# A change to a kernel

A Trainium2 kernel in raw Bass for eight cores. Each change is traced through the code before it is run; then its result is given, and at the end why.

## The inputs

From the reference program:

~~~python
kernel_name = 'mk_decoder_preln_d1_seqx_r4_973a48'
~~~

The reference program's inputs, by name, type and shape, before any split over the cores:

~~~text
x: float32 [8, 512, 256]
ctx_1024: float32 [8, 512, 256]
L0_attn_W_in: float32 [768, 256]
L0_attn_W_out: float32 [256, 256]
L0_attn_f_w1: float32 [2, 64, 1]
L0_attn_f_b1: float32 [2, 64]
L0_attn_f_w2: float32 [2, 256, 64]
L0_attn_f_b2: float32 [2, 256]
L0_xattn_ifgate_w: float32 [16, 768]
L0_xattn_ifgate_b: float32 [16]
L0_xattn_outnorm_w: float32 [256]
L0_ffn_W1: float32 [1024, 256]
L0_ffn_b1: float32 [1024]
L0_ffn_W2: float32 [256, 1024]
L0_ffn_b2: float32 [256]
~~~

## The kernel

This version passes the check below. Parts that the changes do not touch are left out, as marked.

~~~python
from contextlib import ExitStack
import numpy as np
from concourse import mybir
F32 = mybir.dt.float32
F32R = mybir.dt.float32r
BF16 = mybir.dt.bfloat16
ALU = mybir.AluOpType
ACT = mybir.ActivationFunctionType
AX_X = mybir.AxisListType.X
P = 128
CORES = 8
L, D = 512, 256
NT = L // P
KT = D // P
HALF = L // 2
ORDER, HID = 2, 64
NFFT = 2 * L
FJ = 4
WORKED = (1, 0, 2, 3)
MATS = 12
NS = 2 * FJ
FC = NS * P
LN_EPS = 1e-5
NH, DH = 8, 32
# ... lines 25 to 33 left out
FF = 1024
# ... lines 35 to 64 left out
def transform_tables():
    slot = np.arange(FJ * P)
    k = np.where(slot < P, 4 * slot, np.where(slot < HALF, 4 * (slot - P) + 2, 2 * (slot - HALF) + 1)).astype(np.float64)
    k_sin = k.copy()
    k_sin[0] = NFFT // 2
    n = np.arange(HALF) + 0.5
    waves = [np.cos(2 * np.pi / NFFT * np.outer(n, k)), np.sin(2 * np.pi / NFFT * np.outer(n, k_sin))]
    parts = [[(w[:P] + w[:P - 1:-1]) / 2, (w[:P] - w[:P - 1:-1]) / 2] for w in waves]
    mats = [(parts[cs][s], j) for j in range(FJ) for cs in range(2) for s in second_folds(j, cs)]
    fwd = np.stack([m[:, j * P:(j + 1) * P] for m, j in mats], axis=1)
    w = np.full(FJ * P, 2.0 / NFFT)
    w[0] = 1.0 / NFFT
    inv = np.stack([(m * w)[:, j * P:(j + 1) * P].T for m, j in mats], axis=1)
    m = np.arange(HALF)
    hc = np.cos(2 * np.pi / NFFT * np.outer(m, k))
    hs = np.sin(2 * np.pi / NFFT * np.outer(m, k))
    nyq = np.cos(np.pi * m)[:, None]
    sums = np.concatenate([hc[:, :HALF], hs[:, HALF:], nyq, 0 * nyq], axis=1)
    hs[:, 0] = 0.0
# ... lines 84 to 92 stand in the diff
    fwd, inv, sums, diffs, fsum = transform_tables()
    line = np.linspace(0.0, 1.0, L, dtype=np.float32)
    time = np.zeros((P, 11), np.float32)
    for i in range(2):
        m = np.arange(i * P, (i + 1) * P)
        time[:, 2 * i] = line[m]
        time[:, 2 * i + 1] = line[np.minimum(L - m, L - 1)]
    time[:, 4] = line[HALF]
    time[1:, 5], time[1:, 6] = 1.0, -1.0
    time[0, 7:11] = 1.0, -1.0, 1.0, 0.0
    s, t = np.arange(P)[:, None], np.arange(P)[None, :]
    mask = np.tile(np.where(s <= t, 0.0, NEG), (1, 2)).astype(np.float32)
    causal = (s <= t).astype(np.float32)
    head = np.arange(P)[:, None] // DH == np.arange(GV)[None, :] // V1
    heads = (head / np.sqrt(DH)).astype(np.float32)
    pick = np.zeros((P, NH, 2, P), np.float32)
# ... lines 109 to 113 left out
class Own:
    def __init__(self, eng, sem):
        self.eng, self.sem, self.n = eng, sem, 0
    def mark(self, ins):
        self.n += 1
        ins.then_inc(self.sem, 1)
    def then(self, ins):
        self.mark(ins)
        self.eng.wait_ge(self.sem, self.n)
def decoder_layer(nc, t_in, c_in, out):
    main = ExitStack()
    with main:
        def put(stack, name, shape, dt=F32):
            return stack.enter_context(nc.sbuf_tensor(name, shape, dt))
        def sb(name, shape, dt=F32):
            return put(main, name, shape, dt)
        def sem(name):
            return main.enter_context(nc.semaphore(name))
        bank = [main.enter_context(nc.psum_tensor(f"bank{i}", [P, 512], F32)) for i in range(8)]
# ... lines 133 to 135 left out
        rb = sb("rb", [P, NT, D])
        ob = sb("ob", [P, NT, D])
# ... lines 138 to 146 left out
        awake = sb("awake", [P, L], BF16)
        onesrow = sb("onesrow", [NH, L])
# ... lines 149 to 152 left out
        gb = sb("gb", [1, 2 * NH])
        gain = sb("gain", [P, D])
        gain1 = sb("gain1", [P, D])
        b1c = sb("b1c", [P, FT])
        b2c = sb("b2c", [P, D])
        w1n = sb("w1n", [P, KT * FF])
# ... lines 159 to 165 stand in the diff
        ctx = sb("ctx", [P, NT, D])
        k_t = sb("k_t", [P, KT, L])
        k_z = sb("k_z", [P, HT, KT, L])
        cv = sb("cv", [P, NT, NH, V1])
        mx2 = sb("mx2", [P, L], F32R)
        pick = sb("pick", [P, NH, 2, P], F32R)
        aw2 = sb("aw2", [P, 2, P], F32R)
        mask = sb("mask", [P, HALF], BF16)
# ... lines 174 to 181 stand in the diff
        xn_t = put(pa, "xn_t", [P, KT, L])
        xf = put(pa, "xf", [P, 2, KT, 2, P])
        xff = put(pa, "xff", [P, 2, KT, 2, P])
        vg = put(pa, "vg", [P, 2, 2, 2, D])
        vf2 = put(pa, "vf2", [P, 2, 2, D])
        g2 = put(pa, "g2", [P, KT, L])
        eo = put(pa, "eo", [P, 2, 2, D])
        minus = put(pa, "minus", [P, 2, D])
        ypm = vf2
        v2 = put(pa, "v2", [P, KT, L])
        pw = ExitStack()
        time = put(pw, "time", [P, 11])
        midway = put(pw, "midway", [P, 2])
# ... lines 195 to 197 left out
        sums = put(pw, "sums", [P, 2, L + 2])
        diffs = put(pw, "diffs", [P, 2, L])
# ... lines 200 to 229 left out
        pmat = put(pb, "pmat", [P, NH, L])
# ... lines 231 to 238 left out
        x3h = put(pc, "x3h", [P, KT, L], F32R)
        x3l = put(pc, "x3l", [P, KT, L], F32R)
        ff = put(pc, "ff", [P, 4, HALF])
        ffh = put(pc, "ffh", [P, 4, HALF], F32R)
        ffl = put(pc, "ffl", [P, 4, HALF], F32R)
        pc.close()
        own_v, own_p = sem("own_v"), sem("own_p")
        s_ldx = [sem(f"s_ldx{i}") for i in range(2)]
        s_ldf, s_ldsum, s_lddif, s_ldw2, s_win, s_fwd, s_inv, s_wout = (sem(n) for n in (
# ... lines 248 to 254 stand in the diff
            "s_midp", "s_mid", "s_fs", "s_fsa", "s_fsv", "s_filt", "s_filta"))
        s_var, s_rstd = sem("s_var"), sem("s_rstd")
        s_xn, s_tp, s_xt, s_xtv, s_xf = sem("s_xn"), sem("s_tp"), sem("s_xt"), sem("s_xtv"), sem("s_xf")
        s_vp, s_va, s_vv = sem("s_vp"), sem("s_va"), sem("s_vv")
        s_f, s_m, s_fu, s_specc, s_specs, s_first, s_b = (sem(n) for n in (
            "s_f", "s_m", "s_fu", "s_specc", "s_specs", "s_first", "s_b"))
        s_e1, s_e2 = sem("s_e1"), sem("s_e2")
        s_gm, s_gmp, s_vsum, s_v1 = sem("s_gm"), sem("s_gmp"), sem("s_vsum"), sem("s_v1")
        s_g2p, s_g2 = sem("s_g2p"), sem("s_g2")
        s_minus, s_eo, s_v2, s_v2p, s_op, s_res = (sem(n) for n in ("s_minus", "s_eo", "s_v2", "s_v2p", "s_op", "s_res"))
        s_gathered = sem("s_gathered")
        s_qs, s_qp, s_qr, s_qa, s_qc, s_quant = (sem(n) for n in ("s_qs", "s_qp", "s_qr", "s_qa", "s_qc", "s_quant"))
        s_qn, s_qtp, s_qt, s_qtv, s_gp, s_th = (sem(n) for n in ("s_qn", "s_qtp", "s_qt", "s_qtv", "s_gp", "s_th"))
        s_fabs, s_fexp, s_fln, s_gi, s_lsg, s_rowi, s_rowf = (sem(n) for n in (
            "s_fabs", "s_fexp", "s_fln", "s_gi", "s_lsg", "s_rowi", "s_rowf"))
        s_sc, s_sca, s_scv, s_scm, s_aw, s_awh, s_mx, s_ms, s_split, s_aw0 = (sem(n) for n in (
            "s_sc", "s_sca", "s_scv", "s_scm", "s_aw", "s_awh", "s_mx", "s_ms", "s_split", "s_aw0"))
        s_ek, s_ent, s_en, s_vs, s_st, s_bd, s_ip, s_in = (sem(n) for n in (
            "s_ek", "s_ent", "s_en", "s_vs", "s_st", "s_bd", "s_ip", "s_in"))
        s_dx, s_ed, s_pm, s_pmp, s_pv, s_num, s_numa, s_sq, s_ng = (sem(n) for n in (
            "s_dx", "s_ed", "s_pm", "s_pmp", "s_pv", "s_num", "s_numa", "s_sq", "s_ng"))
        s_rms, s_rln, s_rf, s_rb = sem("s_rms"), sem("s_rln"), sem("s_rf"), sem("s_rb")
        s_x3, s_xp, s_xh, s_xl, s_fp, s_fr, s_flp, s_fl, s_fo, s_ob = (sem(n) for n in (
# ... lines 278 to 291 left out
        def weighed(n):
            i, h = n // TWINS, 2 * (n % TWINS)
            two, hs = slice(i * HALF, (i + 1) * HALF), slice(h, h + 2)
            return pmat[:, hs, two], sc[:, hs, two], edec[:, hs]
        @block.sync
        def _(sp):
            sp.dma_start(fwb[:].rearrange("p a n -> p (a n)"), t_in["f_wb"].partition_broadcast(P)).then_inc(s_ldf, 16)
            sp.dma_start(time[:], c_in["time"]).then_inc(s_ldf, 16)
            sp.dma_start(sums[:], c_in["sums"]).then_inc(s_ldsum, 16)
            x = t_in["x"].rearrange("(i t p) d -> i p t d", i=2, p=P)
# ... lines 302 to 311 stand in the diff
            sp.dma_start(w1n[:].rearrange("p (k n) -> p k n", k=KT),
                         t_in["w1_t"].rearrange("(k p) n -> p k n", p=P)).then_inc(s_w1, 16)
            sp.dma_start(w2n[:].rearrange("p (f n) -> p f n", f=FT),
                         t_in["w2_t"].rearrange("(f p) n -> p f n", p=P)).then_inc(s_w2, 16)
            sp.dma_start(wout[:], t_in["w_out_t"].rearrange("(k p) n -> p k n", p=P)).then_inc(s_wout, 16)
            sp.dma_start(wg[:], t_in["gate_t"].rearrange("(k p) n -> p k n", p=P)).then_inc(s_gate, 16)
            sp.dma_start(gb[:], t_in["gate_b"].unsqueeze(0)).then_inc(s_gate, 16)
            sp.dma_start(k_t[:], t_in["ctx_t"].rearrange("(k p) t -> p k t", p=P)).then_inc(s_keys, 16)
            sp.wait_ge(s_kzero, 1)
            for j in range(HT):
                rows = slice(j * DH, (j + 1) * DH)
                sp.dma_start(k_z[rows, j], t_in["ctx_t"].rearrange("(k p) t -> p k t", p=P)[rows]).then_inc(s_keys, 16)
            sp.dma_start(ctx[:], t_in["ctx"].rearrange("(t p) d -> p t d", p=P)).then_inc(s_ctx, 16)
            sp.dma_start(causal[:], c_in["causal"]).then_inc(s_causal, 16)
            sp.dma_start(heads[:], c_in["heads"]).then_inc(s_late, 16)
            sp.dma_start(gain[:], t_in["norm_w"].partition_broadcast(P)).then_inc(s_late, 16)
            sp.dma_start(b2c[:], t_in["b2"].partition_broadcast(P)).then_inc(s_late, 16)
            sp.dma_start(b1c[:], t_in["b1"].rearrange("(f p) -> p f", p=P),
                         allow_slow_non_contiguous=True).then_inc(s_late, 16)
            for i, tiles in enumerate(RESULTS):
                sp.wait_ge(s_ob, i + 1)
                sp.dma_start(out.rearrange("(t p) d -> p t d", p=P)[:, tiles], ob[:, tiles]).then_inc(s_out, 16)
            sp.wait_ge(s_out, 16 * len(RESULTS))
# ... lines 335 to 341 stand in the diff
            own.then(pool.memset(half[:], -0.5))
            pool.memset(rounder[:], -ROUND)
            pool.memset(ones[:], 1.0)
            def inverse_root(n, i, two):
                pool.wait_ge(s_var, n)
# ... lines 347 to 350 left out
                    pool.wait_ge(s_b, g - 1)
                m = prod[:, g % 2]
                pool.tensor_tensor(spec[:, g % 2, 0], m[:, 0], m[:, 1], ALU.subtract).then_inc(s_specc, 1)
            inverse_root(1, 0, slice(0, 2))
            inverse_root(2, 0, slice(2, 4))
# ... lines 356 to 361 stand in the diff
            pool.tensor_tensor(wkv[:], wg[:, KT:2 * KT], wg[:, 2 * KT:3 * KT], ALU.add).then_inc(s_wkv, 1)
            pool.wait_ge(s_gm, 1)
            pool.tensor_tensor(gm[:, 2], eo[:, 0], vg[:, 1, 1], ALU.mult).then_inc(s_gmp, 1)
            pool.wait_ge(s_gmp, 1)
            pool.wait_ge(s_gm, 2)
            pool.tensor_tensor(eo[:, 0], gm[:, 0], gm[:, 1], ALU.add).then_inc(s_vsum, 1)
            pool.memset(cv[:, :, :, DH:V1], 1.0)
            for j in range(FJ):
                spectrum(FJ + j)
            pool.wait_ge(s_eo, 3)
            pool.wait_ge(s_g2, KT)
            n, to = conv_tokens(2), gated_tokens(2)
            own.then(pool.tensor_tensor(ypm[:, 1, :, n], eo[:, 0, :, n], eo[:, 1, :, n], ALU.subtract))
            pool.tensor_tensor(v2[:, :, to], ypm[:, 1, :, n], g2[:, :, to], ALU.mult).then_inc(s_v2p, 1)
            inverse_root(3, 1, slice(1, 3))
            inverse_root(4, 1, slice(0, NT, 3))
# ... lines 378 to 380 left out
            pool.tensor_scalar(gain1[:], gain[:], 1.0, None, ALU.add).then_inc(s_gain, 1)
            pool.wait_ge(s_gain, 1)
            def masked(h):
                pool.wait_ge(s_sca, SCALAR_SCORES.index(h) + 1)
                pool.tensor_tensor(sc[:, h].rearrange("p (c t) -> p c t", c=NT), sc[:, h].rearrange("p (c t) -> p c t", c=NT),
                                   causal[:].unsqueeze(1).to_broadcast([P, NT, P]), ALU.mult).then_inc(s_scm, 1)
# ... lines 387 to 396 left out
            pool.tensor_tensor(msum[:], lf[:], mx[:], ALU.add).then_inc(s_ms, 1)
            pool.wait_ge(s_en, 1)
            pool.wait_ge(s_ms, 1)
            def weighted(c):
                i0 = c * (c + 1) // 2
                w = en[:, i0:i0 + c + 1].unsqueeze(3).to_broadcast([P, c + 1, NH, V1])
                pool.tensor_tensor(vs[:, i0:i0 + c + 1], cv[:, 0:c + 1], w, ALU.mult).then_inc(s_vs, 1)
            def weigh_all(n0, n1):
                for n in range(n0, n1):
                    if n in POOL_DECAYS:
# ... lines 407 to 410 left out
                        pool.tensor_tensor(to, score, decay, ALU.mult).then_inc(s_pmp, 1)
# ... lines 412 to 415 left out
            pool.tensor_scalar(floor[:], en[:, PAIRS + NT - 1:NEN], DEN_EPS, None, ALU.add).then_inc(s_floor, 1)
            def gained(i):
# ... lines 418 to 420 left out
                two = slice(2 * i, 2 * i + 2)
                pool.tensor_tensor(ng[:, two], num[:, two, :, 0:DH], gain1[:].rearrange("p (h e) -> p h e", h=NH).unsqueeze(1)
                                   .to_broadcast([P, 2, NH, DH]), ALU.mult).then_inc(s_ng, 1)
            def residual_bias(i):
                two = slice(2 * i, 2 * i + 2)
                pool.tensor_tensor(rb[:, two], res3[:, two], b2c[:].unsqueeze(1).to_broadcast([P, 2, D]), ALU.add).then_inc(s_rb, 1)
            gained(0)
            weigh_all(7, 8)
            inverse_root(5, 2, slice(0, 2))
            gained(1)
            for n in range(POOL_FF):
                pool.wait_ge(s_fr, n + 1)
                pool.tensor_tensor(ffl[:, n % 4], ff[:, n % 4], ffh[:, n % 4].bitcast(F32), ALU.subtract).then_inc(s_flp, 1)
            inverse_root(6, 2, slice(2, 4))
            residual_bias(0)
# ... lines 436 to 441 stand in the diff
            act.wait_ge(s_feat, 2)
            act.activation(feat[:, 2:5], feat[:, 2:5], ACT.Silu).then_inc(s_silu, 1)
# ... lines 444 to 476 stand in the diff
            def second_differences(o):
                for pm in range(2):
                    act.wait_ge((s_b if pm else (s_e1, s_e2)[o]), (o + 1) * FJ if pm else 1)
                    if o == 0:
                        act.activation(minus[:, pm], bank[pm][:, D:2 * D], ACT.Copy).then_inc(s_minus, 1)
                    else:
                        act.activation(minus[:, pm].rearrange("p (k n) -> p k n", k=KT),
                                       bank[4 + pm][:].rearrange("p (k s n) -> p k s n", k=KT, s=2)[:, :, 1],
                                       ACT.Copy).then_inc(s_minus, 1)
            def first_slot(o):
                n = WORKED.index(0)
                g = o * FJ + n
# ... lines 489 to 500 stand in the diff
                act.activation(wn[:], wn[:], ACT.Copy, bias=ROUND, scale=qrec[:, i:i + 1]).then_inc(s_qa, 1)
            def take_off(i, wn, wq):
                act.wait_ge(s_qc, i + 1)
                act.activation(wq[:], wn[:], ACT.Identity, bias=rounder[:]).then_inc(s_quant, 1)
            scale_round(0, w1n)
            first_slot(1)
            second_differences(1)
            scale_round(1, w2n)
            take_off(0, w1n, w1q)
            for i, t in enumerate(UNFOLDED):
                act.wait_ge(s_gathered, i + 1)
                act.activation(res2[:, t], bank[PROJECTED_BANKS[i]][:, 0:D], ACT.Copy).then_inc(s_res, 1)
            for i in range(2):
                act.wait_ge(s_qtp, 2 * i + 1)
                act.activation(q_t[:, 0, i * HALF:(i + 1) * HALF], bank[(6, 4)[i]][:, i * HALF:(i + 1) * HALF], ACT.Copy).then_inc(s_qt, 1)
            act.wait_ge(s_gp, 1)
            act.activation(th[:], bank[3][:, 0:NT * 2 * NH].rearrange("p (c n) -> p c n", c=NT), ACT.Tanh, scale=1.0 / CAP).then_inc(s_th, 1)
            act.preload_act_table_set("natural_log_exp_and_others")
            act.wait_ge(s_fabs, 1)
            act.activation(fexp[:], fabs[:], ACT.Exp, scale=-1.0).then_inc(s_fexp, 1)
            act.wait_ge(s_fexp, 1)
            act.activation(fln[:], fexp[:], ACT.Ln, bias=ones[:, 0:1]).then_inc(s_fln, 1)
            def scores(h):
                act.wait_ge(s_sc, h + 1)
                act.activation(sc[:, h], bank[SCORE_BANKS[h % HT]][:], ACT.Copy, scale=float(DH) ** -0.5).then_inc(s_sca, 1)
            scores(2)
            act.wait_ge(s_aw, 1)
            for c in range(2):
                act.activation(aw2[2 * DH * c:2 * DH * c + NH],
                               aw[:].rearrange("h (i c s) -> h i c s", i=2, c=2)[:, :, c], ACT.Copy).then_inc(s_awh, 1)
# ... lines 531 to 534 left out
            for c in range(NT - 1):
                i0 = c * (c + 1) // 2
                last = act.activation(ek[:, i0:i0 + c + 1].rearrange("h c s -> h (c s)"), aw[:, 0:(c + 1) * P], ACT.Exp,
                                      bias=nmx[:, c:c + 1])
# ... lines 539 to 548 left out
            act.activation(en[:, 0:PAIRS], bank[2][:, 0:PAIRS * NH].rearrange("p (n r) -> p n r", r=NH), ACT.Copy).then_inc(s_en, 1)
            decays(2)
            decays(3)
            for c in range(1, NT):
                act.activation(ek[:, PAIRS + c - 1], mx[:, c * P:(c + 1) * P], ACT.Exp, scale=-1.0,
                               bias=mx[:, c * P - 1:c * P])
            act.wait_ge(s_ms, 1)
            act.activation(ek[:, PAIRS + NT - 1:NEN].rearrange("h c s -> h (c s)"), msum[:], ACT.Exp,
                           scale=-1.0).then_inc(s_ek, 1)
# ... lines 558 to 563 left out
            act.activation(num[:, 0], bank[4][:, 0:HV].rearrange("p (h e) -> p h e", h=NH), ACT.Copy).then_inc(s_numa, 1)
            act.wait_ge(s_numa, 1)
            squares(0, slice(0, 1)).then_inc(s_sq, 1)
            act.wait_ge(s_ent, 2)
            act.activation(en[:, PAIRS:NEN], bank[2][:, PAIRS * NH:NEN * NH].rearrange("p (n r) -> p n r", r=NH),
                           ACT.Copy).then_inc(s_en, 1)
            decays(5)
            def guess(i):
# ... lines 572 to 575 left out
                act.activation(tiny[:, 6, two], tiny[:, 5, two], ACT.Exp, scale=-0.5).then_inc(s_rf, 1)
            squares(1, slice(1, 2)).then_inc(s_sq, 1)
# ... lines 578 to 580 left out
            def upper(i):
                two = slice(i * HALF, (i + 1) * HALF)
                for k in range(KT):
                    act.wait_ge(s_xp, 2 * i + k + 1)
                    act.activation(x3h[:, k, two], bank[X3_BANKS[i][k]][:, two], ACT.Copy).then_inc(s_xh, 1)
# ... lines 586 to 588 left out
            squares(3, slice(3, 4)).then_inc(s_sq, 1)
            act.wait_ge(s_late, 64)
            for n in range(FF_STEPS):
# ... lines 592 to 600 left out
                act.activation(ff[:, n % 4], bank[b][:, 0:HALF], ACT.Relu, bias=b1c[:, f:f + 1]).then_inc(s_fr, 1)
        @block.tensor
        def _(pe):
            def stay_awake(n, where):
                for _ in range(n):
                    pe.matmul(bank[where][:], awake[:, 0:P], awake[:], start=True, stop=True)
            pe.wait_ge(s_awake, 1)
            stay_awake(10, 7)
            pe.wait_ge(s_ldsum, 16)
            for i in range(2):
                pe.wait_ge(s_fold, i + 1)
                last = pe.matmul(bank[0][:], fold[:, 0, i], sums[:, i, 0:L], start=(i == 0), stop=(i == 1))
            last.then_inc(s_fs, 1)
            pe.matmul(bank[2][:, 0:2], feat[:, 4], time[:, 7:9], start=True, stop=True).then_inc(s_midp, 1)
            pe.wait_ge(s_lddif, 16)
            for i in range(2):
                pe.matmul(bank[1][:], fold[:, 1, i], diffs[:, i], start=(i == 0), stop=False, skip_group_check=True)
            nyquist = bank[1][:, HALF:HALF + 2]
# ... lines 619 to 628 stand in the diff
                pe.wait_ge(s_xn, t + 1)
                for k in range(KT):
                    last = pe.transpose(bank[3 + k][:, t * P:(t + 1) * P], xn[:, t, k * P:(k + 1) * P], ident[:])
# ... lines 632 to 654 stand in the diff
                    pe.wait_ge(s_fu, g - 1)
                for cs in (1, 0) if o else (0, 1):
                    if o and n == 0:
                        pe.wait_ge(s_v1, 2 - part(j, cs))
                    folds = second_folds(j, cs)
                    for i, u in enumerate(folds):
# ... lines 661 to 663 left out
            def part(j, cs):
                return cs if j < FJ // 2 else 1 - cs
            def backward1(n):
                j = WORKED[n]
                if j == 0:
                    pe.wait_ge(s_first, 1)
                for cs in range(2) if j < FJ // 2 else (1, 0):
                    pe.wait_ge(s_specs if cs else s_specc, n + 1)
                    for i, u in enumerate(second_folds(j, cs)):
                        last = pe.matmul(bank[part(j, cs)][:, u * D:(u + 1) * D], inv[:, matrix(j, cs) + i],
                                         spec[:, n % 2, cs], start=(n == 0), stop=(n == FJ - 1),
                                         skip_group_check=True)
                    if n == FJ - 1 and part(j, cs) == 0:
                        last.then_inc(s_e1, 1)
                last.then_inc(s_b, 1)
            def backward2(n):
# ... lines 680 to 682 left out
                for cs in range(2) if j < FJ // 2 else (1, 0):
                    pe.wait_ge(s_specs if cs else s_specc, FJ + n + 1)
                    folds, m = second_folds(j, cs), matrix(j, cs)
                    for k in range(KT):
                        last = pe.matmul(bank[4 + part(j, cs)][:, k * HALF + folds[0] * P:k * HALF + (folds[-1] + 1) * P],
                                         spec[:, n % 2, cs, k * P:(k + 1) * P],
                                         inv[:, m:m + len(folds)].rearrange("p s a -> p (s a)"),
                                         start=(n == 0 and k == 0), stop=(n == FJ - 1), skip_group_check=True)
                    if n == FJ - 1 and part(j, cs) == 0:
                        last.then_inc(s_e2, 1)
                last.then_inc(s_b, 1)
            def gate2(k):
                for c in range(KT):
                    last = pe.matmul(bank[2 + k][:], win[:, c, 2 * D + k * P:2 * D + (k + 1) * P], xn_t[:, c],
                                     start=(c == 0), stop=(c == KT - 1))
                last.then_inc(s_g2p, 1)
            def magnitude(i, where):
                pe.wait_ge(s_qs, i + 1)
                pe.matmul(bank[where][:, 0:2], ones[:], qsum[:, i:i + 1].to_broadcast([P, 2]), start=True, stop=True).then_inc(s_qp, 1)
            pe.wait_ge(s_va, 2)
            pe.wait_ge(s_vv, 2)
# ... lines 704 to 729 stand in the diff
                    last = pe.matmul(bank[3][:, c * 2 * NH:(c + 1) * 2 * NH], src[:, k, c * P:(c + 1) * P], w[:, k],
# ... lines 731 to 737 stand in the diff
            pe.matmul(bank[3][:, 0:NT * 2 * NH], onesrow[0:1, 0:P], gb[0:1].unsqueeze(1).to_broadcast([1, NT, 2 * NH]),
                      start=True, stop=False, skip_group_check=True)
            gates(False, 0)
            forward(1, 0)
# ... lines 742 to 748 stand in the diff
            forward(1, 3)
            for j in range(1, FJ):
                backward2(j)
            pe.wait_ge(s_wout, 16)
            pe.wait_ge(s_qr, 2)
            pe.wait_ge(s_fu, 2 * FJ)
            for i, t in enumerate(UNFOLDED):
                pe.matmul(bank[PROJECTED_BANKS[i]][:, 0:D], ident[:], res[:, t], start=True, stop=False)
            for i, t in enumerate(UNFOLDED):
                if t == 2:
                    pe.wait_ge(s_v2p, 1)
                else:
                    pe.wait_ge(s_v2, 1 + sum(u != 2 for u in UNFOLDED[:i]))
# ... lines 762 to 766 left out
            for i, t in enumerate(UNFOLDED):
# ... lines 768 to 789 left out
            def rows(src, where):
# ... lines 791 to 797 left out
            rows(gi, 6).then_inc(s_rowi, 1)
            scores(2)
            pe.wait_ge(s_lsg, 1)
            rows(lsg, 2).then_inc(s_rowf, 1)
# ... lines 802 to 934 left out
        def _(dve):
            own = Own(dve, own_v)
            dve.memset(awake[:], 0.0).then_inc(s_awake, 1)
# ... lines 938 to 950 left out
            def variances(i, tiles):
                dve.tensor_scalar(var[:, i, tiles], mv[:, i, tiles, 1], LN_EPS, None, ALU.add).then_inc(s_var, 1)
# ... lines 953 to 959 left out
            def normalise(n, i, src, dst, done, two):
                dve.wait_ge(s_rstd, n)
                for t in range(NT)[two]:
                    dve.tensor_scalar(dst[:, t], src[:, t], mv[:, i, t, 0:1], rstd[:, i, t:t + 1],
                                      ALU.subtract, ALU.mult).then_inc(done, 1)
            dve.wait_ge(s_silu, 1)
            dve.scalar_tensor_tensor(fold[:, 0, 0], feat[:, 1], time[:, 5:6], feat[:, 0], ALU.mult, ALU.add)
            dve.scalar_tensor_tensor(fold[:, 1, 0], feat[:, 1], time[:, 6:7], feat[:, 0], ALU.mult, ALU.add).then_inc(s_fold, 1)
            dve.wait_ge(s_silu, 2)
            dve.tensor_tensor(fold[:, 0, 1], feat[:, 2], feat[:, 3], ALU.add)
            dve.tensor_tensor(fold[:, 1, 1], feat[:, 2], feat[:, 3], ALU.subtract).then_inc(s_fold, 1)
            for i in range(2):
                dve.wait_ge(s_ldx[i], 16)
# ... lines 973 to 984 stand in the diff
            dve.wait_ge(s_xt, 1)
            for pm, op in enumerate((ALU.add, ALU.subtract)):
                dve.tensor_tensor(xf[:, pm, :, 0], xn_t[:, :, 0:P], xn_t[:, :, L - 1:L - 1 - P:-1], op)
                dve.tensor_tensor(xf[:, pm, :, 1], xn_t[:, :, HALF - 1:P - 1:-1], xn_t[:, :, HALF:HALF + P], op).then_inc(s_xf, 1)
# ... lines 989 to 1017 stand in the diff
                both = bank[6 + g % 2][:].rearrange("p (a d) -> p a d", a=2)
                m = prod[:, g % 2]
                dve.tensor_tensor(m[:, 0:2], both, filt[:, o, j:j + FJ + 1:FJ], ALU.mult).then_inc(s_m, 1)
                dve.tensor_tensor(m[:, 2], xs, filt[:, o, j], ALU.mult)
                dve.tensor_tensor(m[:, 3], xc, filt[:, o, FJ + j], ALU.mult).then_inc(s_fu, 1)
# ... lines 1023 to 1025 left out
                dve.tensor_tensor(spec[:, g % 2, 1], m[:, 2], m[:, 3], ALU.add).then_inc(s_specs, 1)
            def scale(i, where):
                dve.wait_ge(s_qp, i + 1)
                own.then(dve.tensor_scalar(qden[:, i:i + 1], bank[where][:, 0:1], 1.0 / (FF * D), Q_EPS, ALU.mult, ALU.add))
                dve.reciprocal(qrec[:, i:i + 1], qden[:, i:i + 1]).then_inc(s_qr, 1)
            def clip(i, wn):
                dve.wait_ge(s_qa, i + 1)
                dve.tensor_scalar(wn[:], wn[:], ROUND + 1.0, ROUND - 1.0, ALU.min, ALU.max).then_inc(s_qc, 1)
            def unfold(plus, minus, near, far):
                own.mark(dve.tensor_tensor(near, plus, minus, ALU.add))
                own.then(dve.tensor_tensor(far, plus, minus, ALU.subtract))
            def unfold_tokens(pm):
                dve.wait_ge(s_minus, pm + 1)
                unfold(bank[pm][:, 0:D], minus[:, pm], eo[:, pm, 0], eo[:, pm, 1])
            def unfold_channels(pm, far):
                n = slice(HALF - 1, P - 1, -1) if far else slice(0, P)
                dve.tensor_tensor(eo[:, pm, :, n], bank[4 + pm][:].rearrange("p (k s n) -> p k s n", k=KT, s=2)[:, :, 0],
                                  minus[:, pm].rearrange("p (k n) -> p k n", k=KT),
                                  ALU.subtract if far else ALU.add).then_inc(s_eo, 1)
            def joined(t):
                n = conv_tokens(t)
                own.mark(dve.tensor_tensor(ypm[:, t // 2, :, n], eo[:, 0, :, n], eo[:, 1, :, n], ALU.add if t < 2 else ALU.subtract))
            def gated(t):
                n, to = conv_tokens(t), gated_tokens(t)
                dve.tensor_tensor(v2[:, :, to], ypm[:, t // 2, :, n], g2[:, :, to], ALU.mult).then_inc(s_v2, 1)
# ... lines 1051 to 1065 stand in the diff
            dve.tensor_tensor(gm[:, 1], eo[:, 1], vg[:, 1, 1], ALU.mult).then_inc(s_gm, 1)
            own.then(dve.tensor_tensor(gm[:, 3], eo[:, 1], vg[:, 0, 1], ALU.mult))
            dve.wait_ge(s_gmp, 1)
            own.then(dve.tensor_tensor(eo[:, 1], gm[:, 2], gm[:, 3], ALU.add))
            fold_again(1)
# ... lines 1071 to 1076 stand in the diff
            scale(1, 2)
            clip(0, w1n)
            dve.wait_ge(s_minus, 3)
            unfold_channels(0, True)
            unfold_channels(0, False)
            dve.wait_ge(s_minus, 4)
            dve.wait_ge(s_g2, KT)
# ... lines 1084 to 1115 left out
            for i in range(2):
                dve.wait_ge(s_qtp, 2 * i + 2)
                dve.tensor_copy(q_t[:, 1, i * HALF:(i + 1) * HALF], bank[(7, 5)[i]][:, i * HALF:(i + 1) * HALF]).then_inc(s_qtv, 1)
            clip(1, w2n)
            def scores(h):
                dve.wait_ge(s_sc, h + 1)
                dve.scalar_tensor_tensor(sc[:, h].rearrange("p (c t) -> p c t", c=NT),
                                         bank[SCORE_BANKS[h % HT]][:].rearrange("p (c t) -> p c t", c=NT), float(DH) ** -0.5,
                                         causal[:].unsqueeze(1).to_broadcast([P, NT, P]), ALU.mult, ALU.mult).then_inc(s_scv, 1)
# ... lines 1125 to 1128 left out
            dve.scalar_tensor_tensor(fabs[:], fone[:], -1.0, fone[:], ALU.mult, ALU.max).then_inc(s_fabs, 1)
            dve.tensor_scalar(gi[:], th[:, :, 0:NH], CAP, None, ALU.mult).then_inc(s_gi, 1)
# ... lines 1131 to 1137 left out
            dve.tensor_tensor(lsg[:], fmin[:], fone[:], ALU.add).then_inc(s_lsg, 1)
# ... lines 1139 to 1146 left out
            dve.tensor_scalar(nmx[:], mx[:, P - 1::P], -1.0, None, ALU.mult).then_inc(s_mx, 1)
# ... lines 1148 to 1153 left out
            def own_heads(i):
                cs = (slice(0, 1), slice(1, 3))[i]
                for k in range(KT):
                    dve.wait_ge(s_st, KT * i + k + 1)
                    dve.tensor_tensor(bd[:, k, cs], bank[k][:, cs.start * GV:cs.stop * GV].rearrange("p (c e) -> p c e", e=GV),
                                      heads[:].unsqueeze(1).to_broadcast([P, cs.stop - cs.start, GV]), ALU.mult).then_inc(s_bd, 1)
            def from_states(i):
                cs = (slice(0, 1), slice(1, 3))[i]
                for k in range(KT):
# ... lines 1163 to 1165 left out
                    dve.tensor_tensor(inter[:, cs, hs], bank[k][:, cs.start * GV:cs.stop * GV].rearrange(
                        "p (c h e) -> p c h e", h=HT, e=V1), w, ALU.mult).then_inc(s_in, 1)
                dve.wait_ge(s_in, KT * (i + 1))
            def numerators(c):
                dve.wait_ge(s_pv, c + 1)
                dve.tensor_tensor(num[:, c], bank[(4, 5, 6, 2)[c]][:, 0:HV].rearrange("p (h e) -> p h e", h=NH),
                                  inter[:, c - 1], ALU.add).then_inc(s_num, 1)
# ... lines 1173 to 1178 left out
            def mean_squares(i, two):
# ... lines 1180 to 1182 left out
                dve.scalar_tensor_tensor(v[:, two], ms[:, two], 1.0 / DH, d2[:, two], ALU.mult, ALU.add).then_inc(s_rms, 1)
# ... lines 1184 to 1203 left out
            def result(tiles):
# ... lines 1205 to 1208 left out
                dve.tensor_tensor(ob[:, tiles], rb[:, tiles], bank[4 + i][:, n].rearrange("p (t d) -> p t d", d=D),
                                  ALU.add).then_inc(s_ob, 1)
            low, high = slice(0, 2), slice(2, 4)
            def weigh_all(n0, n1):
                for n in range(n0, n1):
                    if n not in POOL_DECAYS:
# ... lines 1215 to 1218 left out
                        dve.scalar_tensor_tensor(to, decay, BOUND, score, ALU.min, ALU.mult).then_inc(s_pm, 1)
# ... lines 1220 to 1260 left out
def kernel(x, ctx_1024, L0_attn_W_in, L0_attn_W_out, L0_attn_f_w1, L0_attn_f_b1, L0_attn_f_w2, L0_attn_f_b2,
# ... lines 1262 to 1268 left out
    f_w2b = np.stack([np.concatenate([w2[0], b2[0], rest]), np.concatenate([b2[1], rest, w2[1]])])
# ... lines 1270 to 1277 left out
    dram = lambda name, a, kind="ExternalInput": nc.dram_tensor(name, a.shape, mybir.dt.from_np(a.dtype), kind=kind).ap()
    t_in = {n: dram(f"in_{n}_dram", a) for n, a in per_core[0].items()}
    c_in = {n: dram(f"table_{n}_dram", a) for n, a in consts.items()}
# ... lines 1281 to 1286 left out
~~~

## The check

Each version is built for the chip and then run in the instruction-level simulator with its race detector on. The run must end, and the outputs must be finite and agree with the reference within bounds. A version can fail by a data race, a semaphore race, a deadlock, NaN or inf, wrong values, a read of memory that it has not written, or a refusal by the build. The simulator fills memory that was never written with NaN and refuses most reads of bytes that still belong to an earlier tile.

## Change 1, to the kernel above

~~~diff
--- before.py
+++ after.py
@@ -84,9 +84,8 @@
     diffs = np.concatenate([hc[:, HALF:], hs[:, :HALF]], axis=1)
     tile = lambda a: a.reshape(HALF // P, P, -1).transpose(1, 0, 2)
     t = np.arange(L)
-    full_c, full_s = np.cos(2 * np.pi / NFFT * np.outer(t, k)).sum(0), np.sin(2 * np.pi / NFFT * np.outer(t, k)).sum(0)
-    full_s[0] = np.cos(np.pi * t).sum()
-    fsum = np.concatenate([full_c, full_s])[None]
+    full_s = np.sin(2 * np.pi / NFFT * np.outer(t, k)).sum(0)
+    fsum = full_s[HALF:].reshape(2, P).T
     f = lambda a: np.ascontiguousarray(a, dtype=np.float32)
     return f(fwd), f(inv), f(tile(sums)), f(tile(diffs)), f(fsum)
 def tables():
@@ -159,7 +158,6 @@
         w2n = sb("w2n", [P, FT * D])
         w1q = sb("w1q", [P, KT * FF], F32R)
         w2q = sb("w2q", [P, FT * D], F32R)
-        qpart = sb("qpart", [P, 2, 4])
         qsum = sb("qsum", [P, 2])
         qden = sb("qden", [P, 2])
         qrec = sb("qrec", [P, 2])
@@ -174,8 +172,11 @@
         causal = sb("causal", [P, P])
         heads = sb("heads", [P, GV])
         pa = ExitStack()
-        fspec = put(pa, "fspec", [P, ORDER, FC])
-        fw2 = put(pa, "fw2", [P, ORDER, D])
+        fspec = put(pa, "fspec", [P, FC])
+        fw2 = put(pa, "fw2", [P, D])
+        fb2 = put(pa, "fb2", [P, ORDER, D])
+        fb0 = put(pa, "fb0", [1, ORDER, D])
+        fsum = put(pa, "fsum", [P, 2])
         filt = put(pa, "filt", [P, ORDER, NS, D])
         fwd = put(pa, "fwd", [P, MATS, P])
         inv = put(pa, "inv", [P, MATS, P])
@@ -248,7 +249,8 @@
             "s_ldf", "s_ldsum", "s_lddif", "s_ldw2", "s_win", "s_fwd", "s_inv", "s_wout"))
         s_ctx, s_keys, s_gate, s_w1, s_w2, s_late, s_causal, s_cast, s_out = (sem(n) for n in (
             "s_ctx", "s_keys", "s_gate", "s_w1", "s_w2", "s_late", "s_causal", "s_cast", "s_out"))
-        s_awake, s_ident, s_rows0, s_kzero = (sem(n) for n in ("s_awake", "s_ident", "s_rows0", "s_kzero"))
+        s_awake, s_ident, s_kzero = (sem(n) for n in ("s_awake", "s_ident", "s_kzero"))
+        s_ldb2, s_ldfs, s_fb0, s_fixed, s_biased = (sem(n) for n in ("s_ldb2", "s_ldfs", "s_fb0", "s_fixed", "s_biased"))
         s_wkv, s_gain, s_floor = sem("s_wkv"), sem("s_gain"), sem("s_floor")
         s_feat, s_silu, s_fold = sem("s_feat"), sem("s_silu"), sem("s_fold")
         s_midp, s_mid, s_fs, s_fsa, s_fsv, s_filt, s_filta = (sem(n) for n in (
@@ -302,10 +304,9 @@
             for i in range(2):
                 sp.dma_start(res[:, 2 * i:2 * i + 2], x[i]).then_inc(s_ldx[i], 16)
             sp.dma_start(diffs[:], c_in["diffs"]).then_inc(s_lddif, 16)
-            sp.dma_start(fw2[:], t_in["f_w2b"].rearrange("o p d -> p o d")).then_inc(s_ldw2, 16)
-            sp.wait_ge(s_rows0, 1)
-            sp.dma_start(fspec[HID:HID + 1, 0], c_in["fsum"]).then_inc(s_ldw2, 16)
-            sp.dma_start(fspec[0:1, 1], c_in["fsum"]).then_inc(s_ldw2, 16)
+            for o in range(ORDER):
+                rows = slice(o * HID, (o + 1) * HID)
+                sp.dma_start(fw2[rows], t_in["f_w2b"][o, rows]).then_inc(s_ldw2, 16)
             sp.dma_start(win[:], t_in["w_in_t"].rearrange("(k p) n -> p k n", p=P)).then_inc(s_win, 16)
             sp.dma_start(fwd[:], c_in["fwd"]).then_inc(s_fwd, 16)
             sp.dma_start(inv[:], c_in["inv"]).then_inc(s_inv, 16)
@@ -335,7 +336,6 @@
         @block.gpsimd
         def _(pool):
             own = Own(pool, own_p)
-            pool.memset(fspec[:], 0.0).then_inc(s_rows0, 1)
             own.then(pool.memset(ident[:], 0.0))
             pool.affine_select(out=ident[:], in_=ident[:], compare_op=ALU.not_equal, fill=1.0, base=0,
                                pattern=[[-1, P]], channel_multiplier=1).then_inc(s_ident, 1)
@@ -356,6 +356,11 @@
             pool.memset(k_z[:], 0.0).then_inc(s_kzero, 1)
             pool.dma_start(pick[:], c_in["pick"]).then_inc(s_cast, 16)
             pool.dma_start(mask[:], c_in["mask"]).then_inc(s_cast, 16)
+            pool.wait_ge(s_ldb2, 32)
+            pool.tensor_scalar(fb0[:], fb2[0:1], float(L), None, ALU.mult).then_inc(s_fb0, 1)
+            pool.wait_ge(s_fb0, 1)
+            pool.wait_ge(s_filta, ORDER)
+            pool.tensor_tensor(filt[0:1, :, 0], filt[0:1, :, 0], fb0[:], ALU.add).then_inc(s_fixed, 1)
             for j in range(FJ):
                 spectrum(j)
             pool.wait_ge(s_gate, 32)
@@ -436,6 +441,9 @@
             residual_bias(1)
         @block.scalar
         def _(act):
+            for o in range(ORDER):
+                act.dma_start(fb2[:, o], t_in["f_w2b"][o, HID - o * HID].partition_broadcast(P)).then_inc(s_ldb2, 16)
+            act.dma_start(fsum[:], c_in["fsum"]).then_inc(s_ldfs, 16)
             act.preload_act_table_set("silu_and_others")
             act.wait_ge(s_feat, 1)
             act.activation(feat[:, 0:2], feat[:, 0:2], ACT.Silu).then_inc(s_silu, 1)
@@ -444,33 +452,31 @@
             act.wait_ge(s_midp, 1)
             act.activation(midway[:], bank[2][:, 0:2], ACT.Copy).then_inc(s_mid, 1)
             act.wait_ge(s_fs, 1)
-            act.wait_ge(s_rows0, 1)
             act.wait_ge(s_mid, 1)
             sines = 3 * HALF
-            for o in range(ORDER):
-                rows = slice(o * HID, (o + 1) * HID)
-                plus, minus_ = midway[rows, 0:1], midway[rows, 1:2]
-                act.activation(fspec[rows, o, 0:P], bank[0][rows, 0:P], ACT.Identity, bias=plus)
-                act.activation(fspec[rows, o, P:HALF], bank[0][rows, P:HALF], ACT.Identity, bias=minus_)
-                act.activation(fspec[rows, o, sines:FC:2], bank[0][rows, HALF:L:2], ACT.Identity, bias=plus)
-                act.activation(fspec[rows, o, sines + 1:FC:2], bank[0][rows, HALF + 1:L:2], ACT.Identity,
-                               bias=minus_).then_inc(s_fsa, 1)
+            plus, minus_ = midway[:, 0:1], midway[:, 1:2]
+            act.activation(fspec[:, 0:P], bank[0][:, 0:P], ACT.Identity, bias=plus)
+            act.activation(fspec[:, P:HALF], bank[0][:, P:HALF], ACT.Identity, bias=minus_)
+            act.activation(fspec[:, sines:FC:2], bank[0][:, HALF:L:2], ACT.Identity, bias=plus)
+            act.activation(fspec[:, sines + 1:FC:2], bank[0][:, HALF + 1:L:2], ACT.Identity, bias=minus_).then_inc(s_fsa, 1)
             act.wait_ge(s_tp, 1)
             act.activation(xn_t[:, 0], bank[3][:], ACT.Copy).then_inc(s_xt, 1)
-            def filter_copy(o, i, where):
-                act.wait_ge(s_filt, NS // 2 * o + i + 1)
-                act.activation(filt[:, o, 2 * i:2 * i + 2], bank[where][:].rearrange("p (n d) -> p n d", d=D),
-                               ACT.Copy).then_inc(s_filta, 1)
+            def filter_copy(i, n, banks):
+                act.wait_ge(s_filt, n)
+                for o, where in enumerate(banks):
+                    act.activation(filt[:, o, 2 * i:2 * i + 2], bank[where][:].rearrange("p (n d) -> p n d", d=D),
+                                   ACT.Copy).then_inc(s_filta, 1)
+            def magnitudes(i, wn):
+                act.wait_ge((s_w1, s_w2)[i], 16)
+                act.activation((ob, rb)[i][:].rearrange("p t d -> p (t d)").bitcast(BF16), wn[:], ACT.Abs, accum_out=qsum[:, i:i + 1]).then_inc(s_qs, 1)
             def values_gate(i, where):
                 act.wait_ge(s_vp, i + 1)
                 act.activation(vg[:, i // 2, 1], bank[where][:].rearrange("p (a d) -> p a d", a=2),
                                ACT.Copy).then_inc(s_va, 1)
-            filter_copy(0, 0, 5)
-            filter_copy(0, 1, 6)
+            filter_copy(0, 1, (5, 6))
             values_gate(0, 0)
             values_gate(2, 2)
-            filter_copy(0, 2, 7)
-            filter_copy(0, 3, 4)
+            filter_copy(2, 2, (4, 5))
             def gate_copy(k):
                 act.wait_ge(s_g2p, k + 1)
                 act.activation(g2[:, k], bank[2 + k][:], ACT.Copy).then_inc(s_g2, 1)
@@ -489,12 +495,12 @@
                 act.wait_ge(s_specc, g + 1)
                 act.wait_ge(s_specs, g + 1)
                 act.activation(spec[0:1, n % 2], prod[0:1, n % 2, 0:2], ACT.Copy).then_inc(s_first, 1)
+            first_slot(0)
+            magnitudes(0, w1n)
+            second_differences(0)
             gate_copy(0)
-            first_slot(0)
-            second_differences(0)
             gate_copy(1)
-            for i, where in enumerate((5, 4, 3, 2)):
-                filter_copy(1, i, where)
+            magnitudes(1, w2n)
             act.activation(identb[:], ident[:], ACT.Copy)
             def scale_round(i, wn):
                 act.wait_ge(s_qr, i + 1)
@@ -619,10 +625,12 @@
             for i in range(2):
                 pe.matmul(nyquist, fold[:, 0, i], sums[:, i, L:L + 2], start=False, stop=False, skip_group_check=True)
             pe.matmul(nyquist, feat[:, 4], time[:, 9:11], start=False, stop=True, skip_group_check=True).then_inc(s_fs, 1)
-            def filters(o, i, where):
+            def filters(i, banks):
                 for n in range(2 * i, 2 * i + 2):
-                    last = pe.matmul(bank[where][:, (n % 2) * D:(n % 2 + 1) * D], fspec[:, o, n * P:(n + 1) * P], fw2[:, o],
-                                     start=True, stop=True)
+                    for o, where in enumerate(banks):
+                        rows = slice(o * HID, (o + 1) * HID)
+                        last = pe.matmul(bank[where][:, (n % 2) * D:(n % 2 + 1) * D], fspec[rows, n * P:(n + 1) * P], fw2[rows],
+                                         start=True, stop=True, tile_position=(rows.start, 0))
                 last.then_inc(s_filt, 1)
             pe.wait_ge(s_ident, 1)
             for t in range(NT):
@@ -632,23 +640,21 @@
                     if t == NT - 1:
                         last.then_inc(s_tp, 1)
             pe.wait_ge(s_fsa, 1)
-            pe.wait_ge(s_ldw2, 48)
-            filters(0, 0, 5)
-            pe.wait_ge(s_fsv, 1)
-            filters(0, 1, 6)
+            pe.wait_ge(s_ldw2, 32)
+            filters(0, (5, 6))
             pe.wait_ge(s_win, 16)
             for i in range(4):
                 pm, gate = i // 2, i % 2 == 0
                 pe.wait_ge(s_xf, i + 1)
                 if i == 1:
-                    pe.wait_ge(s_fsv, ORDER)
+                    pe.wait_ge(s_fsv, 1)
                 for u in range(2):
                     for k in range(KT):
                         last = pe.matmul(bank[i][:, u * D:(u + 1) * D], (xf if gate else xff)[:, pm, k, u],
                                          win[:, k, D:2 * D] if gate else win[:, k, 0:D], start=(k == 0), stop=(k == KT - 1))
                 last.then_inc(s_vp, 1)
-            filters(0, 2, 7)
-            filters(0, 3, 4)
+            pe.wait_ge(s_filta, 1)
+            filters(2, (4, 5))
             def forward(o, n):
                 g, j = o * FJ + n, WORKED[n]
                 if g >= 2:
@@ -704,26 +710,21 @@
             pe.wait_ge(s_filta, 2)
             pe.wait_ge(s_fwd, 16)
             forward(0, 0)
-            pe.wait_ge(s_filta, 3)
             forward(0, 1)
-            gate2(0)
+            filters(1, (2, 3))
+            pe.wait_ge(s_filta, 4)
+            filters(3, (4, 5))
             pe.wait_ge(s_inv, 16)
             backward1(0)
             forward(0, 2)
             backward1(1)
             forward(0, 3)
             backward1(2)
-            pe.wait_ge(s_filta, 4)
+            backward1(3)
+            pe.wait_ge(s_biased, 2 * ORDER)
+            gate2(0)
+            gate2(1)
             magnitude(0, 4)
-            pe.wait_ge(s_fsa, ORDER)
-            filters(1, 0, 5)
-            backward1(3)
-            gate2(1)
-            pe.wait_ge(s_qr, 1)
-            filters(1, 1, 4)
-            pe.wait_ge(s_g2, 2)
-            filters(1, 2, 3)
-            filters(1, 3, 2)
             def gates(q, c):
                 src, w = (q_t, wg) if q else (k_t, wkv)
                 for k in range(KT):
@@ -731,7 +732,7 @@
                                      start=False, stop=(q and k == KT - 1),
                                      skip_group_check=True)
                 return last
-            pe.wait_ge(s_filta, 7)
+            pe.wait_ge(s_g2, KT)
             pe.wait_ge(s_wkv, 1)
             pe.wait_ge(s_keys, 16 * (1 + HT))
             pe.wait_ge(s_gate, 32)
@@ -742,7 +743,6 @@
             forward(1, 1)
             for c in range(1, NT):
                 gates(False, c)
-            pe.wait_ge(s_filta, 8)
             magnitude(1, 2)
             forward(1, 2)
             backward2(0)
@@ -973,12 +973,8 @@
                 token_stats(0, res, slice(2 * i, 2 * i + 2))
             for i in range(2):
                 normalise(1 + i, 0, res, xn, s_xn, slice(2 * i, 2 * i + 2))
-            dve.wait_ge(s_rows0, 1)
             dve.wait_ge(s_fs, 2)
-            def spectrum_copy(o):
-                rows = slice(o * HID, (o + 1) * HID)
-                dve.tensor_copy(fspec[rows, o, HALF:3 * HALF], bank[1][rows, :]).then_inc(s_fsv, 1)
-            spectrum_copy(0)
+            dve.tensor_copy(fspec[:, HALF:3 * HALF], bank[1][:]).then_inc(s_fsv, 1)
             dve.wait_ge(s_tp, 2)
             dve.tensor_copy(xn_t[:, 1], bank[4][:]).then_inc(s_xtv, 1)
             dve.wait_ge(s_xtv, 1)
@@ -989,29 +985,36 @@
                 dve.wait_ge(s_xf, 2 * pm + 1)
                 dve.tensor_tensor(xff[:, pm, :, 0], xf[:, pm, :, 0], xf[:, pm, :, 1], ALU.add)
                 dve.tensor_tensor(xff[:, pm, :, 1], xf[:, pm, :, 0], xf[:, pm, :, 1], ALU.subtract).then_inc(s_xf, 1)
-                if pm == 0:
-                    spectrum_copy(1)
-            def magnitudes(i, wn, q0, q1):
-                dve.wait_ge((s_w1, s_w2)[i], 16)
-                for q in range(q0, q1):
-                    last = dve.tensor_reduce(qpart[:, i, q:q + 1], wn[:, q * 512:(q + 1) * 512], AX_X, ALU.add,
-                                             apply_absolute_value=True)
-                own.then(last)
-                if q1 == 4:
-                    dve.tensor_reduce(qsum[:, i:i + 1], qpart[:, i], AX_X, ALU.add).then_inc(s_qs, 1)
             def values_copy(i):
                 dve.wait_ge(s_vp, i + 1)
                 dve.tensor_copy(vg[:, i // 2, 0], bank[i][:].rearrange("p (a d) -> p a d", a=2)).then_inc(s_vv, 1)
             values_copy(1)
-            magnitudes(0, w1n, 0, 3)
             values_copy(3)
+            def biased_cosines():
+                dve.wait_ge(s_ldb2, 16 * ORDER)
+                dve.wait_ge(s_filt, 3)
+                for o in range(ORDER):
+                    dve.tensor_tensor(filt[:, o, 2:4], bank[2 + o][:].rearrange("p (n d) -> p n d", d=D),
+                                      fb2[:, o:o + 1].to_broadcast([P, 2, D]), ALU.add).then_inc(s_biased, 1)
+            def biased_sines():
+                dve.wait_ge(s_ldfs, 16)
+                dve.wait_ge(s_filt, 4)
+                for o in range(ORDER):
+                    for n in range(2):
+                        last = dve.scalar_tensor_tensor(filt[:, o, FJ + 2 + n], fb2[:, o], fsum[:, n:n + 1],
+                                                        bank[4 + o][:, n * D:(n + 1) * D], ALU.mult, ALU.add)
+                    last.then_inc(s_biased, 1)
             def products(o, n):
                 g, j = o * FJ + n, WORKED[n]
                 dve.wait_ge(s_f, g + 1)
                 if g >= 2:
                     dve.wait_ge(s_specc, g - 1)
-                if n == 0:
-                    dve.wait_ge(s_filta, NS // 2 * (o + 1))
+                if o == 0 and n == 0:
+                    dve.wait_ge(s_filta, 2 * ORDER)
+                if o == 0 and j == 0:
+                    dve.wait_ge(s_fixed, 1)
+                if o == 0 and n == FJ // 2:
+                    dve.wait_ge(s_biased, 2 * ORDER)
                 if n >= 2 and WORKED[n - 2] == 0:
                     dve.wait_ge(s_first, o + 1)
                 xc, xs = bank[6 + g % 2][:, 0:D], bank[6 + g % 2][:, D:2 * D]
@@ -1051,15 +1054,12 @@
             def fold_again(pm):
                 dve.tensor_tensor(vf2[:, pm, 0], eo[:, pm, 0], eo[:, pm, 1], ALU.add)
                 dve.tensor_tensor(vf2[:, pm, 1], eo[:, pm, 0], eo[:, pm, 1], ALU.subtract).then_inc(s_v1, 1)
-            magnitudes(0, w1n, 3, 4)
             products(0, 0)
             products(0, 1)
-            magnitudes(1, w2n, 0, 2)
+            biased_cosines()
+            biased_sines()
             products(0, 2)
-            magnitudes(1, w2n, 2, 3)
             products(0, 3)
-            magnitudes(1, w2n, 3, 4)
-            scale(0, 4)
             unfold_tokens(0)
             dve.tensor_tensor(gm[:, 0], eo[:, 0], vg[:, 0, 1], ALU.mult).then_inc(s_gm, 1)
             unfold_tokens(1)
@@ -1071,6 +1071,7 @@
             dve.wait_ge(s_vsum, 1)
             fold_again(0)
             products(1, 0)
+            scale(0, 4)
             products(1, 1)
             products(1, 2)
             products(1, 3)
~~~

### Trace

1. Hunks in diff order.
 - Tables: `fsum` becomes `full_s[HALF:].reshape(2, P).T`, shape [128, 2].
 - SBUF: `qpart` goes. `fspec` becomes [P, FC], `fw2` [P, D]. New: `fb2`, `fb0`, `fsum`.
 - Semaphores: `s_rows0` goes; `s_ldb2, s_ldfs, s_fb0, s_fixed, s_biased` arrive.
 - Sync: two half-row `fw2` loads. Pool: memset gone, a correction of `filt[0:1, :, 0]` added.
 - ACT: three DMAs, merged spectrum copies, `filter_copy` for slots 0,1 and 4,5, `magnitudes` with scratch in `ob`/`rb`, a new order.
 - PE: `filters(i, banks)` with row tiles; `s_qr` 1 and several `s_filta` waits removed; `gate2` and `magnitude(0, 4)` moved.
 - DVE: one spectrum copy, `biased_cosines`, `biased_sines`, new `products` waits, `scale(0, 4)` moved behind `products(1, 0)`.

2. Is the algebra right? Over t = 0..511 with period 1024, even k other than 0 give zero cosine and sine sums. k = 0 gives 512. Odd k give cosine sum 1 and sine sum cot(πk/1024). Slots 2,3 hold odd k, so the bias enters with weight 1 in `filt[:, o, 2:4]`. `filt[:, o, FJ + 2 + n]` is slots 6,7 with weight `fsum[:, n]`. Slots 4,5 need none, because old `full_s[0]`, an alternating sum, is 0. Slot 0 needs 512·b2 on partition 0, which is `fb2[0:1]` times `float(L)`. The values agree.

3. Does `fb2` fetch the bias rows? `f_w2b` is `[w2[0], b2[0], rest]` and `[b2[1], rest, w2[1]]`. `HID - o * HID` gives 64 and 0, the two bias rows. The `fw2` rows 0:64 and 64:128 take w2[0] and w2[1]. Two increments of 16 meet `s_ldw2` 32 and `s_ldb2` 32, so only full totals are waited for.

4. Are all `fspec` columns written without the memset? ACT writes 0:128, 128:256 and the two interleaved halves of 768:1024; DVE writes 256:768. That covers 1024 columns on all partitions. `filters(0)` reads 0:256 after `s_fsa` 1. `filters(2)` reads 512:768 after `s_fsv` 1, waited for at i = 1. Covered.

5. Row tiles: n = 0 writes bank 5 from rows 0:64 and bank 6 from rows 64:128; n = 1 repeats this at columns 256:512. Different row tiles never share a bank within a call. Matmuls complete in program order by the Trainium skill's "TensorE: Matmul & The Clock Gate", so one increment on the last suffices.

6. `s_filt` counts in PE order: filters 0, 2, 1, 3 give 1, 2, 3, 4. Waits are 1 (ACT, banks 5,6), 2 (ACT, banks 4,5), 3 (DVE, banks 2,3), 4 (DVE, banks 4,5). `s_filta` ends at 4. `filters(2, (4, 5))` waits for `s_filta` 1, the copy of bank 5; bank 4's transpose was read before `s_xf` 4. `filters(1, (2, 3))` follows `s_va` 2 and `s_vv` 2. `filters(3, (4, 5))` follows `s_filta` 4. These reuses are ordered.

7. `products(0, 0)`, j = 1, reads slots 1 and 5 after `s_filta` 4. `products(0, 1)`, j = 0, reads slots 0 and 4 after `s_fixed` 1. `products(0, 2)`, j = 2, waits for `s_biased` 4 = 2 + 2. Pool's write follows `s_filta` 2, both slot 0 copies, and the read of `fb0` follows `s_fb0` 1. Closed.

8. Deadlock? PE reaches `backward1(0)` with filters 1 and 3 already issued. `backward1(1)` needs `s_first` 1, which ACT issues before `magnitudes(0, w1n)`. `second_differences(0)` needs `s_e1` 1 and `s_b` 4, both ahead of `gate2`. The two `gate2` calls need `s_biased` 4, raised before `products(0, 2)`. `magnitude(0, 4)` needs `s_qs` 1 from ACT. `forward(1, 0)` needs `s_v1`, from DVE code ahead of `products(1, 0)`. No cycle.

9. `magnitudes`: `ob` and `rb` hold 4·256 fp32 = 4096 bytes = 2048 bf16, matching 2048 elements of `w1n` or `w2n`. The accumulator output is the fp32 `qsum`. The result store and `residual_bias` come far behind `s_qs`. Space falls: `fspec` and `fw2` lose 5 KiB, the new names add about 4 KiB. How `pb` and `pc` overlay `pa` after the shift is left out.

10. Bank 4 after `magnitude(0, 4)`: who reads it and who writes next? The reader is `scale(0, 4)`: `bank[where][:, 0:1]`, then the reciprocal raises `s_qr` to 1. The removed `pe.wait_ge(s_qr, 1)` protected the next writer. The next writer of bank 4 is now `backward2(0)`, `bank[4 + part(j, cs)]` with j = 1, cs = 0.

11. What orders them? PE before `backward2(0)`: `magnitude(1, 2)` waits for `s_qs` 2 (ACT, before any `s_qr` wait there). `forward(1, 2)`, g = 6, waits for `s_fu` 5. `backward2(0)` waits for `s_specc` 5 and `s_specs` 5. `s_fu` 5 and `s_specs` 5 are raised inside `products(1, 0)`; `s_specc` 5 is Pool's, for the same g. DVE issues `scale(0, 4)` only after `products(1, 0)`. None of these values implies that the read is done. PE's remaining `s_qr` wait is `s_qr` 2, behind all of `backward2`. The head of `backward2` (680-682) is left out; j = 1 is not the slot that needs `s_first`.

12. Do the bytes overlap? For k ≡ 2 mod 4 the cosine changes sign under n → 255 − n, so j = 1 uses fold 1, columns 128:256 and 384:512. The read is column 0. Column 0 is first written by `backward2(1)`, behind `s_first` 2, which ACT raises after `scale_round(0, w1n)` waited for `s_qr` 1. So the same bytes are ordered but the bank is not. The Trainium skill's page "PSUM — Partial Sum Buffer" says that a TensorE write and a VectorE read of one bank and quadrant collide even at different addresses, and asks for a guard by bank.

13. Other bank reuse: `magnitude(0, 4)` follows `s_biased` 4; `gates` in bank 3 follows `s_g2` 2; bank 2 in `magnitude(1, 2)` does too. Its next use waits for `s_qr` 2. These hold.

14. Weighing: values, waits and coverage hold. The one gap is bank 4, between `scale(0, 4)` and `backward2(0)`, after `pe.wait_ge(s_qr, 1)` went. In time the short read probably precedes the write, since `forward(1, 2)` stands between, so a check of actual overlap or of equal bytes would let it pass. A check of ordering per bank would report it. The forecast is a PSUM bank conflict, with considerable doubt.

Verdict before the run: it fails with a data race (chance of passing: 48 in 100).

### Result

The version failed with a data race.

~~~text
PsumBankConflict: PSUM bank conflict (core 0): PE WRITE(bank4) and the earlier DVE READ(bank4) both use PSUM bank 4, partitions 0-31, and nothing orders them: the earlier instruction is DVE instruction #78 and engine PE is only synchronized with DVE instructions through #76.
Prior Instruction I-1157 : DVE TensorScalarPtr wait:S[s_qp]>=1 out=[dt.float32@qden_set:[[2, 128], [1, 1]]] in=[dt.float32@bank4_set:[[512, 128], [1, 1]], 0.000003814697265625, 0.00001] op0=AluOpType.mult reverse0=False op1=AluOpType.add reverse1=False apply_transpose=False is_tensor_scalar_addr=False is_scalar_tensor_tensor=False is_tensor_tensor_scan=False negate_second_output=False  update:S[own_v]++1
Current Instruction I-565 :  PE Matmult wait:S[s_specc]>=5 out=[dt.float32@bank4_set+128:[[512, 128], [1, 128]]] in=[dt.float32@inv_set+256:[[1536, 128], [1, 128]], dt.float32@spec_set:[[1024, 128], [1, 128]]] start_tensor_calc=True stop_tensor_calc=False tile_size=(128, 128) tile_position=(0, 0) 
~~~

## Trying a fix

Steps 10 to 12 found it. The earlier instruction #78, reading column 0 for `qden`, is the `tensor_scalar` of `scale(0, 4)`; the PE write at `bank4_set+128` is k = 0 of `backward2(0)`. `s_specc` 5 brings DVE only through #76. The removed `pe.wait_ge(s_qr, 1)` must return, now ahead of `backward2(0)`.

~~~diff
--- before.py
+++ after.py
@@ -746,4 +746,5 @@
             magnitude(1, 2)
             forward(1, 2)
+            pe.wait_ge(s_qr, 1)
             backward2(0)
             forward(1, 3)
~~~

`s_qr` 1 is raised by the reciprocal, which follows the completed read of bank 4, so the write is ordered. No cycle arises: `scale(0, 4)` needs only `products(1, 0)` and `s_qp` 1, fed by `forward(1, 0)` and `magnitude(0, 4)`, both earlier on PE. The later `s_qr` 2 covers bank 2. The main risk is a fault hidden behind this one, for instance in the left-out overlays of `pb` and `pc` on `pa`, or in the scratch use of `ob` and `rb`. Chance of passing: 84 in 100.

The patched version passed the check.

The run confirms that the restored order satisfies the race detector, and the check reports no second fault; the patched version was not run on a chip. The patch cures the fault: the reciprocal that raises `s_qr` follows the completed read. It gives up only the freedom of `backward2(0)` and the PE work behind it to start before that reciprocal ends. The sentence before the patch that credits #76 to `s_specc` 5 needs a correction. The write's own wait is `s_specc` 5, but #76 fits the product `m[:, 3]` that raises `s_fu` 5, for which PE waits in `forward(1, 2)`; the addition into `spec` would be #77 and the read is #78. Pool's wait before `s_specc` 5 stands in left-out lines, and its subtraction uses only `m[:, 0]` and `m[:, 1]`, which are made before #76.

## Why change 1 failed

The rule is that two engines' accesses to one PSUM bank and quadrant need an order between them, whichever columns they touch; the message and the Trainium skill's page "PSUM — Partial Sum Buffer" both go by bank. Before the change, the wait in front of `filters(1, 1, 4)` put the read ahead of all later PE writes of the bank.

On a chip, overlap in time would raise the collision error. The short read probably ends before `forward(1, 2)` does, so actual harm is not shown (not run).

The trace in hindsight. Steps 10 to 12 decided the case, and they hold. The message also settles the doubt in step 14: ordering per bank is checked, not overlap in time.

Step 11 rested partly on the left-out head of `backward2`; the message shows that nothing there covered the read. Step 9 left the overlay of `pb` and `pc` open; the patched version, with the same layout, shows no fault there in the simulator.

To carry over. When a change removes a wait that guarded a PSUM bank, or moves the bank's reader later on its engine, find the next access to that bank and quadrant by another engine, and check that some wait before it implies the read itself, even where the columns differ.
